# A change to a kernel

A Trainium2 kernel in raw Bass. Each change is traced through the code before it is run; then its result is given, and at the end why.

## The inputs

From the reference program:

~~~python
kernel_name = 'mk_audio_tower_d4_tok_audfeat1024_r4_0fc6c4'
~~~

The reference program's inputs, by name, type and shape:

~~~text
x: float32 [32, 375, 80]
L0_tok_W1: float32 [640, 256]
L0_tok_b1: float32 [256]
L0_tok_W2: float32 [256, 256]
L0_tok_b2: float32 [256]
L0_tok_gamma: float32 [256]
L0_tok_beta: float32 [256]
L0_attn_ln_g: float32 [256]
L0_attn_ln_b: float32 [256]
L0_attn_w_qkv: float32 [768, 256]
L0_attn_b_qkv: float32 [768]
L0_attn_w_ent: float32 [1, 256]
L0_attn_b_ent: float32 [1]
L0_attn_w_out: float32 [256, 256]
L0_attn_b_out: float32 [256]
L0_ffn_weight_int8: int8 [256, 256]
L0_ffn_weight_scale: float32 [256, 1]
L0_ffn_bias: float32 [256]
L1_attn_Wqkv: float32 [256, 768]
L1_attn_bqkv: float32 [768]
L1_attn_Wproj: float32 [256, 256]
L1_attn_bproj: float32 [256]
L1_ffn_w_freq_real: float32 [256, 256]
L1_ffn_w_freq_imag: float32 [256, 256]
L1_ffn_bias: float32 [256]
L2_attn_w_attn: float32 [256, 768]
L2_attn_w_proj: float32 [256, 256]
L2_attn_lambda_q1: float32 [8]
L2_attn_lambda_q2: float32 [8]
L2_attn_lambda_k1: float32 [8]
L2_attn_lambda_k2: float32 [8]
L2_attn_gamma: float32 [16]
L2_ffn_Wr: float32 [256, 8]
L2_ffn_W1: float32 [8, 256, 1024]
L2_ffn_W2: float32 [8, 1024, 256]
L3_attn_W_in: float32 [256, 1024]
L3_attn_conv_w: float32 [512, 4]
L3_attn_conv_b: float32 [512]
L3_attn_W_x: float32 [512, 48]
L3_attn_W_dt: float32 [16, 512]
L3_attn_b_dt: float32 [512]
L3_attn_A_log: float32 [512, 16]
L3_attn_D: float32 [512]
L3_attn_W_out: float32 [512, 256]
L3_attn_gamma: float32 [256]
L3_attn_beta: float32 [256]
L3_ffn_gw1: float32 [64, 256]
L3_ffn_gb1: float32 [64]
L3_ffn_gw2: float32 [8, 64]
L3_ffn_gb2: float32 [8]
L3_ffn_qWm: float32 [256, 256]
L3_ffn_qU: float32 [8, 256, 16]
L3_ffn_qS: float32 [8, 16]
L3_ffn_qV: float32 [8, 16, 256]
L3_ffn_qb: float32 [256]
L3_ffn_kWm: float32 [256, 256]
L3_ffn_kU: float32 [8, 256, 16]
L3_ffn_kS: float32 [8, 16]
L3_ffn_kV: float32 [8, 16, 256]
L3_ffn_kb: float32 [256]
L3_ffn_vWm: float32 [256, 256]
L3_ffn_vU: float32 [8, 256, 16]
L3_ffn_vS: float32 [8, 16]
L3_ffn_vV: float32 [8, 16, 256]
L3_ffn_vb: float32 [256]
L3_ffn_oWm: float32 [256, 256]
L3_ffn_oU: float32 [8, 256, 16]
L3_ffn_oS: float32 [8, 16]
L3_ffn_oV: float32 [8, 16, 256]
L3_ffn_ob: float32 [256]
~~~

## The kernel

This version passes the check below. Parts that the changes do not touch are left out, as marked.

~~~python
import math
from contextlib import ExitStack
import numpy as np
import concourse.bass as bass
from concourse import mybir
F32 = mybir.dt.float32
BF16 = mybir.dt.bfloat16
I8 = mybir.dt.int8
I32 = mybir.dt.int32
U32 = mybir.dt.uint32
ACT = mybir.ActivationFunctionType
ALU = mybir.AluOpType
AX = mybir.AxisListType
P = 128
B = 32
FRAMES, BANDS = 375, 80
STRIDE, WINDOW = 4, 8
T = 93
D = 256
DC = D // P
GU = 4
G = B // GU
# ... lines 23 to 26 left out
class Chain:
    def __init__(self, eng, sem, base=0):
        self.eng, self.sem, self.base = eng, sem, base
    def link(self, ins):
        self.base = self.base + 1
        ins.then_inc(self.sem, 1)
        self.eng.wait_ge(self.sem, self.base)
class Scope:
    def __init__(self, nc, name):
        self.nc, self.name, self.stack, self.semaphores = nc, name, ExitStack(), []
# ... lines 37 to 43 left out
    def sb(self, name, shape, dt=F32):
        return self.stack.enter_context(self.nc.sbuf_tensor(f"{self.name}_{name}", shape, dt))
    def ps(self, name, shape, dt=F32):
        return self.stack.enter_context(self.nc.psum_tensor(f"{self.name}_{name}", shape, dt))
    def sem(self, name):
        self.semaphores.append(self.nc.alloc_semaphore(f"{self.name}_{name}"))
        return self.semaphores[-1]
def constants(nc, top, shared):
    shared["ident"] = ident = top.sb("ident", [P, P])
# ... lines 53 to 60 stand in the diff
            @block.gpsimd
            def _(pool):
                pool.memset(ident[:, :], 0.0).then_inc(filled, 1)
                pool.memset(minus_half[:, :], -0.5).then_inc(filled, 1)
                pool.memset(blank[:, :], 0.0).then_inc(filled, 1)
                pool.wait_ge(filled, 3)
                pool.affine_select(out=ident[:, :], in_=ident[:, :], compare_op=ALU.not_equal, fill=1.0, base=0,
                                   pattern=[[-1, P]], channel_multiplier=1).then_inc(filled, 1)
# ... lines 69 to 73 left out
def tokenizer(nc, shared, dram):
    hidden, ident, minus_half = shared["hidden"], shared["ident"], shared["minus_half"]
    BLOCK = STRIDE * BANDS
    NBLK = T + 1
    rows = [P, P, BLOCK - 2 * P]
    with Scope(nc, "tok") as s:
# ... lines 80 to 86 left out
        stat = s.sb("stat", [P, DC, G, 6])
# ... lines 88 to 106 left out
        with nc.Block() as block:
# ... lines 108 to 174 left out
            def _(dve):
                with dve.Fori(0, G) as g:
                    for c in range(DC):
                        dve.wait_ge(second_relu, 2 * g + c + 1)
                        dve.bn_stats(stat[:, c, g, :], hid2[:, c, bass.ds(g * GT, GT)]).then_inc(step, 1)
                dve.wait_ge(step, 2 * G)
                steps = Chain(dve, step, 2 * G)
                for c in range(DC):
                    steps.link(dve.bn_aggr(agg[:, c, :], stat[:, c, :, :]))
# ... lines 184 to 188 left out
                dve.tensor_tensor(fold[:, 3, :], cols[:, 3, :], fold[:, 0, :], ALU.subtract).then_inc(folded, 1)
                with dve.Fori(0, G) as g:
                    for u in range(GU):
                        dve.wait_ge(turned, 4 * g + u + 1)
                        dve.tensor_copy(hidden[0:T, 4 * g + u, :], pst[0:T, u % 2, 0:D]).then_inc(placed, 1)
                        measure_dve(dve, shared, 4 * g + u, placed, 4 * g + u + 1)
            @block.gpsimd
            def _(pool):
# ... lines 197 to 209 stand in the diff
        self.spread = s.sem(prefix + "spread")
        self.rooted = s.sem(prefix + "rooted")
        self.normed = s.sem(prefix + "normed")
        self.turned = s.sem(prefix + "turned")
        self.xT_ready = s.sem(prefix + "xT_ready")
def norm_statistics_dve(dve, n, source, eps, first_only=False):
    if not n.known:
        with dve.Fori(0, G) as g:
            for u in range(GU):
                dve.bn_stats(n.stat[0:T, GU * g + u, :], source[0:T, GU * g + u, :]).then_inc(n.measured, 1)
        dve.wait_ge(n.measured, B)
    mean_e, m2_e, mean_o, m2_o = (n.stat[0:T, :, k] for k in (1, 2, 4, 5))
# ... lines 222 to 224 left out
    dve.tensor_tensor(t[1], mean_e, mean_o, ALU.subtract).then_inc(n.step, 1)
    dve.tensor_tensor(t[2], m2_e, m2_o, ALU.add).then_inc(n.step, 1)
    steps.base = 3
    dve.wait_ge(n.step, 3)
    dve.tensor_scalar(n.mean[0:T, :], t[0], 0.5, None, ALU.mult).then_inc(n.step, 1)
# ... lines 230 to 234 left out
def measure_dve(dve, shared, b, added, count):
    dve.wait_ge(added, count)
    dve.bn_stats(shared["stat"][0:T, b, :], shared["hidden"][0:T, b, :])
def norm_root_pool(pool, n, minus_half):
    pool.wait_ge(n.spread, 1)
    for part in (slice(0, GU), slice(GU, B)):
        pool.tensor_tensor(n.rstd[0:T, part], n.tmp[0:T, 0, part], minus_half[0:T, part], ALU.pow).then_inc(n.rooted, 1)
def norm_group_dve(dve, n, g, source, rounds=0):
# ... lines 243 to 247 left out
    for u in range(GU):
        b = GU * g + u
        dve.tensor_scalar(n.xn[0:T, u, :], source[0:T, b, :], n.mean[0:T, bass.ds(b, 1)], n.rstd[0:T, bass.ds(b, 1)],
                          ALU.subtract, ALU.mult).then_inc(n.normed, 1)
# ... lines 252 to 261 left out
def norm_group_act(act, n, g, banks, scale=None, shift=None):
    act.wait_ge(n.turned, GU * g + GU)
    for c in range(DC):
        act.activation(n.xT[:, c, :], banks[:, c, 0:GT], ACT.Identity,
                       bias=0.0 if shift is None else shift[:, c:c + 1],
                       scale=1.0 if scale is None else scale[:, c:c + 1]).then_inc(n.xT_ready, 1)
class Attention:
    def __init__(self, s, maps, causal, exp_scale):
# ... lines 270 to 279 left out
        self.only = s.sb("only", [P, self.variants])
# ... lines 281 to 283 left out
        self.split = s.sb("split", [P, self.split_width], BF16)
# ... lines 285 to 298 left out
        self.const_ready = s.sem("att_const")
# ... lines 300 to 338 left out
def attention_constants_pool(pool, a):
# ... lines 340 to 342 left out
    pool.memset(a.split[:, :], 0.0).then_inc(a.const_ready, 1)
    pool.wait_ge(a.const_ready, 4)
    for part in range(2):
        pool.affine_select(out=a.sel[:, :, :], in_=a.sel[:, :, :], compare_op=ALU.not_equal, fill=1.0,
                           base=-part * a.maps, pattern=[[-1, a.maps], [0, T]],
                           channel_multiplier=1).then_inc(a.const_ready, 1)
        pool.wait_ge(a.const_ready, 5 + part)
    if a.causal:
# ... lines 351 to 363 left out
        if a.merged:
            pool.affine_select(out=a.sel[:, :, :], in_=a.sel[:, :, :], compare_op=ALU.not_equal, fill=1.0,
                               base=-2 * a.maps, pattern=[[0, a.maps], [-1, T]],
                               channel_multiplier=1).then_inc(a.const_ready, 1)
def attention_constants_dve(dve, a, ident):
    rows = ident[:, :].rearrange("p (h v e) -> p v h e", h=2, v=a.variants)
# ... lines 370 to 377 left out
def attention_pool(pool, a, root=None):
# ... lines 379 to 381 left out
    def cut(b, buf, c):
# ... lines 383 to 386 left out
        pool.tensor_copy(a.k[:, buf, c, :], a.k_all[:, c, bass.ds(b * T, T)]).then_inc(a.cut_ready, 1)
# ... lines 388 to 405 left out
def attention_pe(pe, a, ident, ident16, w_out, before_out=None, extra_out=None):
# ... lines 407 to 483 left out
    def utterance(b, buf, first, last, second=False):
# ... lines 485 to 500 left out
    pe.wait_ge(a.v_ready if a.v_gated is None else a.v_gated, B)
# ... lines 502 to 531 left out
def attention_dve(dve, a, steps, contexts, add, finish=None, shared=None):
# ... lines 533 to 537 left out
    def split(b):
        dve.wait_ge(a.maxed, 2 + (b + 1) * a.units)
        dve.tensor_copy(a.split[0:T, 0:a.maps], a.negmax[0:T, :]).then_inc(a.half_split, 1)
        dve.wait_ge(a.half_split, b + 1)
        dve.tensor_tensor(a.split[0:T, a.maps:2 * a.maps], a.negmax[0:T, :], a.split[0:T, 0:a.maps],
                          ALU.subtract).then_inc(a.split_ready, 1)
        dve.wait_ge(a.split_ready, b + 1)
# ... lines 545 to 583 left out
class GroupSteps:
    def __init__(self, eng, sem, base, per):
        self.eng, self.sem, self.base, self.per = eng, sem, base, per
# ... lines 587 to 589 left out
    def link(self, ins):
        self.n += 1
        ins.then_inc(self.sem, 1)
        self.eng.wait_ge(self.sem, self.g * self.per + (self.base + self.n))
    def end(self):
        assert self.n == self.per, (self.n, self.per)
def load_rows(eng, tile, vector, sem, rows=T):
# ... lines 597 to 619 left out
def queries_keys_act(act, a, g, q_bias, k_bias):
    for kept, bank, done, ready, bias in ((a.q_all, a.ps_s, a.q_done, a.q_ready, q_bias),
                                          (a.k_all, a.ps_t, a.k_done, a.k_ready, k_bias)):
        for m in range(DC):
            act.wait_ge(done, DC * g + m + 1)
            act.activation(kept[:, m, bass.ds(g * GT, GT)], bank[:, m, 0:GT], ACT.Identity,
                           bias=0.0 if bias is None else bias[:, m:m + 1]).then_inc(ready, 1)
def gated_attention(nc, shared, dram):
    hidden, ident, ident16, minus_half = (shared[k] for k in ("hidden", "ident", "ident16", "minus_half"))
    TEMPERATURE, OUT_SCALE, EPS, EPS2 = 0.1, 0.1, 1e-5, 1e-6
    with Scope(nc, "gattn") as s:
# ... lines 631 to 641 left out
        summed = s.sb("summed", [P, D])
# ... lines 643 to 646 left out
        with nc.Block() as block:
# ... lines 648 to 691 left out
            def _(dve):
# ... lines 693 to 741 left out
                def add(b):
                    dve.wait_ge(a.out_done, b + 1)
                    dve.tensor_tensor(summed[0:T, :], a.ps_g[0:T, 0, 0:D], o_bias[0:T, :], ALU.add).then_inc(a.biased, 1)
# ... lines 745 to 749 left out
def quantised_linear(nc, shared, dram):
    hidden, ident, ident16, minus_half = (shared[k] for k in ("hidden", "ident", "ident16", "minus_half"))
    TE = T + 1
    with Scope(nc, "quant") as s:
# ... lines 754 to 771 left out
        with nc.Block() as block:
# ... lines 773 to 779 left out
            def _(pool):
# ... lines 781 to 783 left out
                pool.partition_all_reduce(most[:, 1:2], most[:, 0:1], P, bass.bass_isa.ReduceOp.max).then_inc(most_ready, 1)
# ... lines 785 to 813 left out
            def _(dve):
                norm_statistics_dve(dve, n, hidden, 1e-5)
                with dve.Fori(0, G) as g:
                    for u in range(GU):
                        b = GU * g + u
                        dve.tensor_scalar(x1[0:T, b, :], hidden[0:T, b, :], n.mean[0:T, bass.ds(b, 1)],
                                          n.rstd[0:T, bass.ds(b, 1)], ALU.subtract, ALU.mult).then_inc(x1_ready, 1)
# ... lines 821 to 836 left out
                def quantise(g):
# ... lines 838 to 844 left out
                    dve.tensor_scalar(xq[0:T, :, :], x, ROUND, None, ALU.subtract).then_inc(rounded, 1)
                def group(g, last):
# ... lines 847 to 853 left out
                    dve.tensor_tensor(y, y, bias[0:T, :].unsqueeze(1).broadcast_to(wide), ALU.add).then_inc(added, 1)
# ... lines 855 to 861 left out
def frequency_linear(nc, shared, dram):
    hidden, ident, minus_half = (shared[k] for k in ("hidden", "ident", "minus_half"))
    with Scope(nc, "freq") as s:
# ... lines 865 to 867 left out
        back = s.sb("back", [P, 2, DC, D])
# ... lines 869 to 872 left out
        summed = s.sb("summed", [P, 2, D])
        ps_t = s.ps("turned", [P, 2, 512])
        ps_y = s.ps("product", [P, 2, 512])
        w_loaded, prepared, fold_done, fold_ready, y_done, step, added = (
            s.sem(k) for k in ("w_loaded", "prepared", "fold_done", "fold_ready", "y_done", "step", "added"))
        with nc.Block() as block:
# ... lines 879 to 889 left out
            def _(act):
                act.wait_ge(w_loaded, 80)
                act.activation(minus_sin[:, :, :], dft[:, 1, :, :], ACT.Copy, scale=-1.0).then_inc(prepared, 1)
                act.activation(back[:, 0, :, :], dft[:, 0, :, :], ACT.Copy, scale=1.0 / D).then_inc(prepared, 1)
                act.activation(back[:, 1, :, :], dft[:, 1, :, :], ACT.Copy, scale=-1.0 / D).then_inc(prepared, 1)
# ... lines 895 to 900 left out
                with act.Fori(0, G) as g:
                    act.wait_ge(y_done, GU * g)
                    norm_group_act(act, n, g, ps_t)
            @block.tensor
            def _(pe):
# ... lines 906 to 925 left out
                def group(g, last):
                    pe.wait_ge(n.xT_ready, 2 * g + 2)
                    for u in range(GU):
# ... lines 929 to 937 left out
                        mm.then_inc(y_done, 1)
                over_groups(pe, group)
            @block.vector
            def _(dve):
# ... lines 942 to 945 left out
                def group(g, last):
# ... lines 947 to 949 left out
                    for u in range(GU):
                        dve.wait_ge(y_done, GU * g + u + 1)
# ... lines 952 to 962 left out
def layer1_attention(nc, shared, dram):
    hidden, ident, ident16, minus_half = (shared[k] for k in ("hidden", "ident", "ident16", "minus_half"))
    TP = 96
    qkv = nc.dram_tensor("qkv_rows", (B, 3, TP, D), F32, kind="Internal").ap()
    with Scope(nc, "rattn") as s:
# ... lines 968 to 971 left out
        rows = s.sb("rows", [P, 2, 3, D])
# ... lines 973 to 975 left out
        summed = s.sb("summed", [P, D])
        in_loaded, out_loaded, rows_clear, y_done, y_copied = (
            s.sem(k) for k in ("in_loaded", "out_loaded", "rows_clear", "y_done", "y_copied"))
# ... lines 979 to 982 left out
        with nc.Block() as block:
            @block.sync
            def _(sync):
# ... lines 986 to 1001 left out
                def group(g, j, last):
                    for u in range(GU):
                        sync.wait_ge(y_copied, 2 * GU * g + (2 * u + 2))
# ... lines 1005 to 1016 left out
            def _(act):
                def turned(kept, done, ready, g):
                    for m in range(DC):
                        act.wait_ge(done, DC * g + (m + 1))
                        act.activation(kept[:, m, bass.ds(g * GT, GT)], a.ps_t[:, m, 0:GT], ACT.Copy).then_inc(ready, 1)
                def group(g, j, last):
                    if g >= 2:
                        turned(a.q_all, a.q_done, a.q_ready, g - 2)
                    if not last:
                        act.wait_ge(y_done, GU * (g + 1))
# ... lines 1027 to 1036 left out
            def _(pe):
# ... lines 1038 to 1050 left out
                def group(g, j, last):
                    pe.wait_ge(n.xT_ready, 2 * g + 2)
                    for u in range(GU):
                        if u == GU - 1 and not last:
                            norm_group_pe(pe, n, g + 1, a.ps_s, ident)
                        if GU * g + u >= 2:
                            pe.wait_ge(y_copied, 2 * (GU * g + u - 1))
# ... lines 1058 to 1061 left out
                        mm.then_inc(y_done, 1)
# ... lines 1063 to 1073 left out
                pe.wait_ge(y_copied, 2 * B)
# ... lines 1075 to 1077 left out
            def _(dve):
# ... lines 1079 to 1089 left out
                def group(g, j, last):
                    if not last:
                        norm_group_dve(dve, n, g + 1, hidden)
                    for u in range(GU):
                        dve.wait_ge(y_done, GU * g + u + 1)
                        if GU * g + u >= 2:
                            dve.wait_ge(stored[u % 2], 32 * g + 16 * (u // 2))
                        dve.tensor_tensor(rows[0:T, u % 2, 0:2, :].rearrange("p a d -> p (a d)"), product(u, 0, 2 * D),
                                          bias[0:T, 0:2 * D], ALU.add).then_inc(y_copied, 1)
                        dve.tensor_tensor(rows[0:T, u % 2, 2, :], product(u, 1, D), bias[0:T, 2 * D:],
                                          ALU.add).then_inc(y_copied, 1)
# ... lines 1101 to 1108 left out
                def context(b, buf):
                    outputs = a.ps_o[0:T, buf, 0:HEADS * (HD + 1)].rearrange("p (h e) -> p h e", h=HEADS)
                    steps.link(dve.reciprocal(a.rden[0:T, 0, :], outputs[:, :, HD]))
                    steps.link(dve.tensor_tensor(a.ctx[0:T, buf, :].rearrange("p (h e) -> p h e", h=HEADS),
                                                 outputs[:, :, 0:HD],
                                                 a.rden[0:T, 0, :].unsqueeze(2).broadcast_to([T, HEADS, HD]), ALU.mult))
# ... lines 1115 to 1117 left out
                def add(b):
                    dve.wait_ge(a.out_done, b + 1)
                    dve.tensor_tensor(summed[0:T, :], a.ps_g[0:T, 0, 0:D], o_bias[0:T, :], ALU.add).then_inc(a.biased, 1)
                    dve.wait_ge(a.biased, b + 1)
                    dve.tensor_tensor(hidden[0:T, b, :], hidden[0:T, b, :], summed[0:T, :], ALU.add).then_inc(a.added, 1)
                dve.wait_ge(a.const_ready, attention_constants_ready(a))
                attention_dve(dve, a, steps, contexts, add, shared=shared)
def differential_attention(nc, shared, dram):
    hidden, ident, ident16, minus_half = (shared[k] for k in ("hidden", "ident", "ident16", "minus_half"))
    LAMBDA_INIT, EPS = 0.8 - 0.6 * math.exp(0.0), 1e-5
    MAPS = 2 * HEADS
    with Scope(nc, "dattn") as s:
        n = Norm(s, shared["stat"])
# ... lines 1131 to 1140 left out
        sent_clear = s.sem("sent_clear")
        LOADS = 6 + P // HD
        with nc.Block() as block:
            @block.sync
            def _(sync):
                sync.dma_start(w_qkv[:, :, :], dram["L2_attn_w_attn"].rearrange("(c p) n -> p c n", p=P)).then_inc(w_loaded, 16)
                sync.dma_start(w_out[:, :, :], dram["L2_attn_w_proj"].rearrange("(c p) n -> p c n", p=P)).then_inc(w_loaded, 16)
# ... lines 1148 to 1154 stand in the diff
                sync.wait_ge(sent_clear, 16)
            @block.gpsimd
            def _(pool):
                norm_root_pool(pool, n, minus_half)
                attention_constants_pool(pool, a)
# ... lines 1160 to 1238 left out
def choose_two_dve(dve, s, steps, score, score2d, rows, wide_shape, restart, work, chosen):
    top, hit, rank, first = work["top"], work["hit"], work["rank"], work["first"]
    flat = lambda x: x[rows, :, :].rearrange("p b e -> p (b e)")
    left = score
    for k in range(2):
        steps.link(dve.tensor_reduce(top[rows, :], left[rows, :, :], AX.X, ALU.max))
        steps.link(dve.tensor_tensor(hit[rows, :, :], left[rows, :, :],
                                     top[rows, :].unsqueeze(2).broadcast_to(wide_shape), ALU.is_equal))
        steps.link(dve.tensor_tensor_scan(flat(rank), flat(restart), flat(hit), 0.0, ALU.mult, ALU.add))
        steps.link(dve.scalar_tensor_tensor(first[k][rows, :, :], rank[rows, :, :], 1.0, hit[rows, :, :],
                                            ALU.is_equal, ALU.mult))
# ... lines 1250 to 1254 left out
def choice_buffers(s, sets, experts):
    work = {k: s.sb(f"choice_{k}", [P, sets, experts]) for k in ("hit", "rank", "left", "first0", "first1")}
    work["first"] = [work["first0"], work["first1"]]
    work["top"] = s.sb("choice_top", [P, sets])
    return work
def split_products(pe, out, w, x, start, stop):
    (w_high, w_low), (x_high, x_low) = w, x
    pe.matmul(out, w_high, x_high, start=start, stop=False)
    pe.matmul(out, w_high, x_low, start=False, stop=False)
    return pe.matmul(out, w_low, x_high, start=False, stop=stop)
EXPERTS, FFN = 8, 1024
# ... lines 1266 to 1271 stand in the diff
        w1 = s.sb("w1", [P, 2, EXPERTS, DC, FFN], BF16)
        w2 = s.sb("w2", [P, 2, EXPERTS, FC, D], BF16)
# ... lines 1274 to 1280 stand in the diff
    hidden, ident, minus_half, sent = (shared[k] for k in ("hidden", "ident", "minus_half", "sent"))
# ... lines 1282 to 1289 stand in the diff
        chosen = s.sb("chosen", [P, B, E])
        restart = s.sb("restart", [P, B, E])
        restart_e = s.sb("restart_e", [P, E, B])
        total = s.sb("total", [P, 2, B])
        lower = s.sb("lower", [P, T])
        ones = s.sb("ones", [P, T])
        count = s.sb("count", [P, 5, E])
        tile_at = s.sb("tile_at", [P, 3, TILES])
        reached = s.sb("reached", [P, TILES, E])
# ... lines 1299 to 1302 left out
        names = ("router_loaded const_ready routed logits_ready step prob_in prob_exp chosen_ready ranked slots_ready "
                 "high_ready low_ready rows_ready").split()
        sem = {k: s.sem(k) for k in names}
        (router_loaded, const_ready, routed, logits_ready, step, prob_in, prob_exp, chosen_ready, ranked, slots_ready,
         high_ready, low_ready, rows_ready) = (sem[k] for k in names)
        stage_loaded = [s.sem(f"stage_loaded{j}") for j in range(STAGES)]
        rows_sent = [s.sem(f"rows_sent{j}") for j in range(SENDING)]
# ... lines 1310 to 1315 left out
        with nc.Block() as block:
# ... lines 1317 to 1328 left out
                                       ).then_inc(stage_loaded[at], 16)
            @block.gpsimd
            def _(pool):
                pool.memset(restart[:, :, :], 1.0).then_inc(const_ready, 1)
                pool.memset(restart_e[:, :, :], 1.0).then_inc(const_ready, 1)
# ... lines 1334 to 1340 stand in the diff
                                   pattern=[[1, T]], channel_multiplier=-1).then_inc(const_ready, 1)
# ... lines 1342 to 1351 stand in the diff
            @block.scalar
            def _(act):
                def high(k):
                    act.wait_ge(stage_loaded[k % STAGES], 16 * (k // STAGES + 1))
# ... lines 1356 to 1386 left out
            def _(dve):
                norm_statistics_dve(dve, n, hidden, 1e-5, True)
                norm_group_dve(dve, n, 0, hidden)
                def low(k):
                    dve.wait_ge(high_ready, k + 1)
                    dve.tensor_tensor(weights(k, 1), stage[:, k % STAGES, :], weights(k, 0), ALU.subtract).then_inc(low_ready, 1)
# ... lines 1393 to 1405 left out
                dve.tensor_tensor(logits[rows, :, :], logits[rows, :, :], total[rows, 0, :].unsqueeze(2).broadcast_to(wide),
                                  ALU.subtract).then_inc(prob_in, 1)
# ... lines 1408 to 1410 left out
                steps.link(dve.tensor_tensor(prob[rows, :, :], prob[rows, :, :],
                                             total[rows, 1, :].unsqueeze(2).broadcast_to(wide), ALU.mult))
# ... lines 1413 to 1423 left out
                steps.link(dve.tensor_tensor(before, upto, held, ALU.subtract))
                steps.link(dve.tensor_scalar(x, upto[:, :, B - 1], 1.0 / ROWS, 0.5 - 0.5 / ROWS, ALU.mult, ALU.add))
                steps.link(dve.tensor_scalar(x, x, ROUND, None, ALU.add))
                steps.link(dve.tensor_scalar(tiles, x, ROUND, None, ALU.subtract))
                steps.link(dve.tensor_tensor_scan(ends, ones[rows, 0:E], tiles, 0.0, ALU.mult, ALU.add))
                steps.link(dve.tensor_tensor(x, ends, tiles, ALU.subtract))
                steps.link(dve.tensor_scalar(first_slot, x, float(ROWS), None, ALU.mult))
                steps.link(dve.tensor_tensor(before, before, first_slot.unsqueeze(2).broadcast_to([T, E, B]), ALU.add))
# ... lines 1432 to 1434 left out
                for k in range(2):
# ... lines 1436 to 1438 left out
                    dve.tensor_copy(slot[rows, k, :], total[rows, k, :]).then_inc(slots_ready, 1)
                    steps.link(dve.tensor_tensor(restart[rows, :, :], one_hot, prob[rows, :, :], ALU.mult))
                    steps.link(dve.tensor_reduce(share[rows, k, :], restart[rows, :, :], AX.X, ALU.add))
                tile_one, tile_number, tile_expert = (tile_at[0:1, k, :] for k in range(3))
                steps.link(dve.tensor_tensor_scan(tile_number, tile_one, tile_one, 0.0, ALU.mult, ALU.add))
                steps.link(dve.tensor_tensor(reached[0:1, :, :], tile_number.unsqueeze(2).broadcast_to([1, TILES, E]),
                                             count[0:1, 2, :].unsqueeze(1).broadcast_to([1, TILES, E]), ALU.is_gt))
                steps.link(dve.tensor_reduce(tile_expert, reached[0:1, :, :], AX.X, ALU.add))
                steps.link(dve.tensor_scalar(tile_expert, tile_expert, float(E - 1), None, ALU.min))
                steps.link(dve.tensor_copy(expert[0:1, :], tile_expert))
                dve.wait_ge(n.turned, B)
# ... lines 1450 to 1477 stand in the diff
        rows_of = lambda dram_rows, t: dram_rows[bass.ds(t * ROWS, ROWS), :].rearrange("(h p) d -> p h d", p=P)
        def over_tiles(eng, body):
            for t in range(2):
                body(t, t, False)
            with eng.Fori(1, (TILES - 1) // 2) as i:
                for j in range(2):
                    body(2 * i + j, j, False)
            body(TILES - 1, (TILES - 1) % 2, True)
        def later(t, first):
            return not isinstance(t, int) or t >= first
        with nc.Block() as block:
            @block.sync
            def _(sync):
# ... lines 1491 to 1518 stand in the diff
                    act.wait_ge(x_turned, t + 1)
                    if later(t, 2):
                        act.wait_ge(h_done, BANKS * (t - 1))
                    act.activation(x_part[:, j, 0, :, :], ps_x[:, j, :, :], ACT.Copy).then_inc(x_high, 1)
                def tile(t, j, last):
                    for q in range(BANKS):
                        act.wait_ge(h_done, BANKS * t + (q + 1))
                        if later(t, 1) or q >= 2:
                            act.wait_ge(act_low, BANKS * t + (q - 1))
                        if later(t, 2):
                            act.wait_ge(y_done, t - 1)
                        act.activation(gelu[:, q % 2, :, :], ps_h[:, q, :, :], ACT.Gelu)
                        act.activation(act1[:, j, 0, PER * q:PER * (q + 1), :], ps_h[:, q, :, :], ACT.Gelu).then_inc(act_high, 1)
                        if q == BANKS - 2 and not last:
                            take(t + 1, 1 - j)
                take(0, 0)
                over_tiles(act, tile)
            @block.tensor
            def _(pe):
                def turn(t, j):
                    pe.wait_ge(x_loaded[j], 8 * (t - j) + 16)
                    if later(t, 2):
                        pe.wait_ge(x_low, t - 1)
                    for c in range(DC):
                        for h in range(HALVES):
                            mm = pe.transpose(ps_x[:, j, c, h * P:(h + 1) * P], x_in[:, j, h, c * P:(c + 1) * P], ident[:, :])
                    mm.then_inc(x_turned, 1)
                def into_hidden(t, j):
                    e = pe.value_load(expert[0:1, bass.ds(t, 1)], min_val=0, max_val=EXPERTS - 1)
                    pe.wait_ge(x_low, t + 1)
                    for q in range(BANKS):
                        if later(t, 1):
                            pe.wait_ge(act_high, BANKS * t + (q + 1 - BANKS))
                        for f in range(PER * q, PER * (q + 1)):
                            for c in range(DC):
                                mm = split_products(pe, ps_h[:, q, f % PER, :],
                                                    [w1[:, part, bass.ds(e, 1), c, f * P:(f + 1) * P].rearrange("p a f -> p (a f)")
                                                     for part in range(2)],
                                                    [x_part[:, j, part, c, :] for part in range(2)], c == 0, c == DC - 1)
                        mm.then_inc(h_done, 1)
                def out_of_hidden(t, j):
                    e = pe.value_load(expert[0:1, bass.ds(t, 1)], min_val=0, max_val=EXPERTS - 1)
                    if later(t, 1):
                        pe.wait_ge(y_copied, t)
                    for h in range(HALVES):
                        for f in range(FC):
                            if h == 0 and f % PER == 0:
                                pe.wait_ge(act_low, BANKS * t + (f // PER + 1))
                            mm = split_products(pe, ps_y[:, j, h, :], [act1[:, j, part, f, h * P:(h + 1) * P] for part in range(2)],
                                                [w2[:, part, bass.ds(e, 1), f, :].rearrange("p a n -> p (a n)") for part in range(2)],
                                                f == 0, f == FC - 1)
                    mm.then_inc(y_done, 1)
                def tile(t, j, last):
                    into_hidden(t, j)
                    if not last:
                        turn(t + 1, 1 - j)
                    if later(t, 1):
                        out_of_hidden(t - 1, 1 - j)
                turn(0, 0)
                over_tiles(pe, tile)
                out_of_hidden(TILES - 1, (TILES - 1) % 2)
            @block.vector
            def _(dve):
# ... lines 1582 to 1592 stand in the diff
                        dve.wait_ge(act_high, BANKS * t + (q + 1))
                        at = slice(PER * q, PER * (q + 1))
                        dve.tensor_tensor(act1[:, j, 1, at, :], gelu[:, q % 2, :, :], act1[:, j, 0, at, :],
                                          ALU.subtract).then_inc(act_low, 1)
                        if q == BANKS - 2 and not last:
                            take(t + 1, 1 - j)
# ... lines 1599 to 1612 stand in the diff
                measure_dve(dve, shared, B - 1, summed, 2 * B)
def over_pairs(eng, body):
    with eng.Fori(0, G // 2 - 1) as i:
        for j in range(2):
            body(2 * i + j, j, False)
# ... lines 1618 to 1630 left out
def state_space(nc, shared, dram):
    hidden, ident, minus_half = (shared[k] for k in ("hidden", "ident", "minus_half"))
    CH, N, TAPS, RANK = 512, 16, 4, 16
    CC = CH // P
    ROWS = RANK + 2 * N
    RING, BUFS = 3, 4
# ... lines 1637 to 1639 left out
    ARTANH = [float(x) for x in fit.convert(kind=np.polynomial.Polynomial).coef]
    with Scope(nc, "ssm") as s:
        n = Norm(s, shared["stat"])
        w_in = s.sb("w_in", [P, DC, 2 * CH])
        w_tap = s.sb("w_tap", [P, TAPS, DC, CH])
        w_x = s.sb("w_x", [P, CC, ROWS])
# ... lines 1646 to 1660 left out
        two = s.sb("two", [P, 1])
# ... lines 1662 to 1682 left out
        sem = {k: s.sem(k) for k in names}
# ... lines 1684 to 1697 left out
        with nc.Block() as block:
            @block.sync
            def _(sync):
# ... lines 1701 to 1708 left out
                def store(g, j):
                    sync.wait_ge(dbc_ready, g + 1)
                    sync.dma_start(scratch[bass.ds(g, 1), :, :].rearrange("g r t -> (g r) t"),
                                   dbc[RANK:RANK + N, j, :]).then_inc(dbc_stored, 16)
# ... lines 1713 to 1727 left out
            def _(pool):
# ... lines 1729 to 1735 left out
                pool.affine_select(out=pick[:, :, :], in_=pick[:, :, :], compare_op=ALU.not_equal, fill=1.0, base=-(RANK + N),
                                   pattern=[[-1, N], [0, P]], channel_multiplier=1).then_inc(const_ready, 1)
# ... lines 1738 to 1759 left out
            def _(act):
# ... lines 1761 to 1765 left out
                def evacuate(g, j, m):
# ... lines 1767 to 1775 left out
                    elif use == "dbc":
                        used(act, c_ready, N * (g - 1))
                        used(act, dbc_stored, 16 * (g - 1))
                        act.activation(dbc[:, j, :], ps_m[0:ROWS, 0:GT], ACT.Copy).then_inc(misc_read, 1)
# ... lines 1780 to 1809 left out
                def group(g, j, last):
                    act.wait_ge(delta_ready, g + 1)
                    for k in range(N):
                        for c in range(CC):
                            act.wait_ge(scanned, CC * N * g + (8 + max(CC * k + c - (RING - 1), 0)))
# ... lines 1815 to 1904 left out
            def _(dve):
# ... lines 1906 to 1943 left out
                def epilogue(g, j):
# ... lines 1945 to 1956 left out
                    mean, apart, both = (ragg[0:T, k, :] for k in range(3))
# ... lines 1958 to 1982 left out
                def group(g, j, last):
                    started = not (isinstance(g, int) and g == 0)
                    for k in range(N):
# ... lines 1986 to 1994 left out
                        dve.tensor_tensor(hC[:, k % 2, :, :], state[:, k % 2, :, :],
                                          ps_c[:, 0:GT].unsqueeze(1).broadcast_to([P, CC, GT]), ALU.mult).then_inc(hc_ready, 1)
# ... lines 1997 to 2021 left out
def expert_attention(nc, shared, dram):
    hidden, ident, ident16, minus_half = (shared[k] for k in ("hidden", "ident", "ident16", "minus_half"))
    E, R, GH = 8, 16, 64
    Q, K, V, O = range(4)
    with Scope(nc, "eattn") as s:
# ... lines 2027 to 2052 left out
        summed = s.sb("summed", [P, D])
# ... lines 2054 to 2060 left out
        with nc.Block() as block:
# ... lines 2062 to 2095 left out
            def _(act):
# ... lines 2097 to 2118 left out
                def ranks_out(b):
                    act.wait_ge(down_o_done, b + 1)
                    act.activation(ranks_o[:, :], a.ps_g[:, 1, 0:T], ACT.Copy,
                                   scale=gated[:, O, bass.ds(b, 1)]).then_inc(a.ranks_ready, 1)
# ... lines 2123 to 2187 left out
            def _(dve):
# ... lines 2189 to 2201 left out
                dve.tensor_scalar(score[rows, 0, :], score[rows, 0, :], total[rows, 0:1], None, ALU.subtract).then_inc(gate_in, 1)
# ... lines 2203 to 2212 left out
                base = steps.base
# ... lines 2214 to 2234 left out
                def add(b):
                    dve.wait_ge(a.out_done, b + 1)
                    dve.tensor_tensor(summed[0:T, :], a.ps_g[0:T, 0, 0:D], o_bias[0:T, :], ALU.add).then_inc(a.biased, 1)
                    dve.wait_ge(a.biased, b + 1)
                    dve.tensor_tensor(hidden[0:T, b, :], hidden[0:T, b, :], summed[0:T, :], ALU.add).then_inc(a.added, 1)
# ... lines 2240 to 2245 left out
        shared = {"hidden": top.sb("hidden", [P, B, D])}
# ... lines 2247 to 2263 left out
        U, V, S = (out[f"L3_ffn_{p}{m}"] for m in "UVS")
# ... lines 2265 to 2286 left out
    return run(nc, [arrays], core_ids=[0]).results[0]["out"]
~~~

## The check

Each version is built for the chip and then run in the instruction-level simulator with its race detector on. The run must end, and the outputs must be finite and agree with the reference within bounds. A version can fail by a data race, a semaphore race, a deadlock, NaN or inf, wrong values, a read of memory that it has not written, or a refusal by the build. The simulator fills memory that was never written with NaN and refuses most reads of bytes that still belong to an earlier tile. The race detector takes semaphore waits and drains, with what follows from them, as order. Queue order serves between TensorE's matmuls and transposes, except in the row-tile case below; on another engine it does not order a compute instruction's write after an earlier compute instruction's read, whatever the distance. It also counts as data races, when nothing orders them, two engines on one PSUM bank and 32-partition quadrant, reads included; two matmuls from different row tiles of one tiling mode into one bank and quadrant; and two Pool instructions in which different Q7 cores both read or both write the same 16 partitions, the cores being counted from each operand's start partition. A wait on an engine's compute instruction covers its earlier compute instructions. Most reads of SBUF or PSUM bytes last written under another tensor's name are refused, padding included.

## Change 1, to the kernel above

~~~diff
--- before.py
+++ after.py
@@ -53,8 +53,8 @@
     shared["ident16"] = ident16 = top.sb("ident16", [P, P], BF16)
     shared["minus_half"] = minus_half = top.sb("minus_half", [P, B])
     shared["stat"] = top.sb("stat", [P, B, 6])
-    shared["blank"] = blank = top.sb("blank", [P, D])
-    shared["sent"] = nc.dram_tensor("moe_sent", (TILES * ROWS, D), F32, kind="Internal").ap()
+    shared["blank"] = blank = top.sb("blank", [P, SENT])
+    shared["sent"] = nc.dram_tensor("moe_sent", (TILES * ROWS, SENT), F32, kind="Internal").ap()
     with Scope(nc, "const") as s:
         filled = s.sem("filled")
         with nc.Block() as block:
@@ -197,13 +197,13 @@
                 pool.wait_ge(shifted, 1)
                 pool.tensor_tensor(fold[:, 1, :], fold[:, 0, :], minus_half[:, 0:DC], ALU.pow).then_inc(rooted, 1)
 class Norm:
-    def __init__(self, s, stat=None, prefix=""):
+    def __init__(self, s, stat=None, prefix="", xn=None):
         self.known = stat is not None
         self.stat = stat if self.known else s.sb(prefix + "stat", [P, B, 6])
         self.tmp = s.sb(prefix + "stat_tmp", [P, 4, B])
         self.mean = s.sb(prefix + "mean", [P, B])
         self.rstd = s.sb(prefix + "rstd", [P, B])
-        self.xn = s.sb(prefix + "xn", [P, GU, D])
+        self.xn = s.sb(prefix + "xn", [P, GU, D]) if xn is None else xn
         self.xT = s.sb(prefix + "xT", [P, DC, GT])
         self.measured = s.sem(prefix + "measured")
         self.step = s.sem(prefix + "norm_step")
@@ -1148,7 +1148,7 @@
                 for k, name in enumerate(("q1", "k1", "q2", "k2")):
                     load_rows(sync, lam[0:T, k, :], dram[f"L2_attn_lambda_{name}"], w_loaded)
                 sync.dma_start(shared["sent"].rearrange("(a p) d -> p a d", p=P),
-                               shared["blank"][:, :].unsqueeze(1).broadcast_to([P, TILES * HALVES, D])).then_inc(sent_clear, 16)
+                               shared["blank"][:, :].unsqueeze(1).broadcast_to([P, TILES * HALVES, SENT])).then_inc(sent_clear, 16)
                 for k in range(P // HD):
                     sync.dma_start(gamma[k * HD:(k + 1) * HD, 0:1], dram["L2_attn_gamma"].rearrange("(e a) -> e a", a=1)
                                    ).then_inc(w_loaded, 16)
@@ -1266,6 +1266,7 @@
 FC = FFN // P
 HALVES = 2
 ROWS = HALVES * P
+SENT = D + 4
 TILES = (2 * B * T + EXPERTS * (ROWS - 1)) // ROWS
 def mixture(nc, shared, dram):
     with Scope(nc, "moe") as s:
@@ -1274,7 +1275,7 @@
         slot = s.sb("slot", [P, 2, B], U32)
         share = s.sb("share", [P, 2, B])
         expert = s.sb("expert", [P, TILES], I32)
-        back = nc.dram_tensor("moe_back", (TILES * ROWS, D), F32, kind="Internal").ap()
+        back = nc.dram_tensor("moe_back", (1 + 2 * B * T, D), F32, kind="Internal").ap()
         dispatch(nc, shared, dram, w1, w2, slot, share, expert)
         expert_tiles(nc, shared, w1, w2, slot, share, expert, back)
 def dispatch(nc, shared, dram, w1, w2, slot, share, expert):
@@ -1282,8 +1283,10 @@
     E = EXPERTS
     JOBS, STAGES, SENDING = 4 * E, 4, GU
     with Scope(nc, "route") as s:
-        n = Norm(s, shared["stat"])
+        sent_rows = s.sb("sent_rows", [P, SENDING, 2, SENT])
+        n = Norm(s, shared["stat"], xn=sent_rows[:, :, 0, 0:D])
         w_router = s.sb("w_router", [P, DC, E])
+        home = s.sb("home", [P, B, 2])
         stage = s.sb("stage", [P, STAGES, FFN])
         logits = s.sb("logits", [P, B, E])
         prob = s.sb("prob", [P, B, E])
@@ -1334,7 +1337,10 @@
                 pool.memset(lower[:, :], 1.0).then_inc(const_ready, 1)
                 pool.memset(ones[:, :], 1.0).then_inc(const_ready, 1)
                 pool.memset(tile_at[:, 0, :], 1.0).then_inc(const_ready, 1)
-                pool.wait_ge(const_ready, 5)
+                pool.memset(sent_rows[:, :, :, D:], 0.0).then_inc(const_ready, 1)
+                pool.iota(home[:, :, :], [[2 * T, B], [1, 2]], base=1, channel_multiplier=2,
+                          allow_small_or_imprecise_dtypes=True).then_inc(const_ready, 1)
+                pool.wait_ge(const_ready, 7)
                 pool.memset(restart[:, :, 0:1], 0.0).then_inc(const_ready, 1)
                 pool.memset(restart_e[:, :, 0:1], 0.0).then_inc(const_ready, 1)
                 pool.affine_select(out=lower[:, :], in_=lower[:, :], compare_op=ALU.is_ge, fill=0.0, base=-1,
@@ -1342,10 +1348,10 @@
                 norm_root_pool(pool, n, minus_half)
                 pool.wait_ge(slots_ready, 2)
                 for b in range(B):
-                    pool.wait_ge(rows_ready, b + 1)
+                    pool.wait_ge(rows_ready, 2 * b + 2)
                     for k in range(2):
                         pool.indirect_dma_start(sent, bass.IndirectOffsetOnAxis(slot[0:T, k, b:b + 1], 0),
-                                                n.xn[0:T, b % SENDING, :], None, bounds_check=TILES * ROWS - 1
+                                                sent_rows[0:T, b % SENDING, k, :], None, bounds_check=TILES * ROWS - 1
                                                 ).then_inc(rows_sent[b % SENDING], 16)
                 for at in range(SENDING):
                     pool.wait_ge(rows_sent[at], 32 * B // SENDING)
@@ -1450,28 +1456,30 @@
                 for b in range(B):
                     if b >= SENDING:
                         dve.wait_ge(rows_sent[b % SENDING], 32 * (b // SENDING))
-                    dve.tensor_scalar(n.xn[rows, b % SENDING, :], hidden[rows, b, :], n.mean[rows, b:b + 1], n.rstd[rows, b:b + 1],
-                                      ALU.subtract, ALU.mult).then_inc(rows_ready, 1)
+                    dve.tensor_copy(sent_rows[rows, b % SENDING, :, D], home[rows, b, :]).then_inc(rows_ready, 1)
+                    dve.tensor_scalar(sent_rows[rows, b % SENDING, :, 0:D], hidden[rows, b, :].unsqueeze(1).broadcast_to([T, 2, D]),
+                                      n.mean[rows, b:b + 1], n.rstd[rows, b:b + 1], ALU.subtract, ALU.mult).then_inc(rows_ready, 1)
                     if G + 2 + b < JOBS:
                         low(G + 2 + b)
                 dve.wait_ge(low_ready, JOBS)
 def expert_tiles(nc, shared, w1, w2, slot, share, expert, back):
     hidden, ident, sent = (shared[k] for k in ("hidden", "ident", "sent"))
     BANKS, PER = 4, FC // 4
-    RING = 8
+    RING = 6
     with Scope(nc, "tiles") as s:
-        x_in = s.sb("x_in", [P, 2, HALVES, D])
+        x_in = s.sb("x_in", [P, 2, HALVES, SENT])
+        home = s.sb("home", [P, 4, HALVES], U32)
         x_part = s.sb("x_part", [P, 2, 2, DC, ROWS], BF16)
         gelu = s.sb("gelu", [P, 2, PER, ROWS])
         act1 = s.sb("act1", [P, 2, 2, FC, ROWS], BF16)
         y = s.sb("y", [P, 2, HALVES, D])
-        got = s.sb("got", [P, RING, D])
+        got = s.sb("got", [P, RING, 2, D])
         ps_x = s.ps("xturned", [P, 2, DC, ROWS])
         ps_h = s.ps("hidden", [P, BANKS, PER, ROWS])
         ps_y = s.ps("product", [P, 2, HALVES, D])
-        names = "x_turned x_high x_low h_done act_high act_low y_done y_copied summed".split()
+        names = "x_turned x_high x_low home_ready h_done act_high act_low y_done y_copied summed".split()
         sem = {k: s.sem(k) for k in names}
-        x_turned, x_high, x_low, h_done, act_high, act_low, y_done, y_copied, summed = (sem[k] for k in names)
+        x_turned, x_high, x_low, home_ready, h_done, act_high, act_low, y_done, y_copied, summed = (sem[k] for k in names)
         x_loaded = [s.sem(f"x_loaded{j}") for j in range(2)]
         y_stored = [s.sem(f"y_stored{j}") for j in range(2)]
         got_loaded = [s.sem(f"got_loaded{j}") for j in range(RING)]
@@ -1491,28 +1499,28 @@
                 def load(t, j):
                     if later(t, 2):
                         sync.wait_ge(x_turned, t - 1)
+                        sync.wait_ge(home_ready, t - 1)
                     sync.dma_start(x_in[:, j, :, :], rows_of(sent, t)).then_inc(x_loaded[j], 16)
-                def store(t, j):
-                    sync.wait_ge(y_copied, t + 2)
-                    sync.dma_start(rows_of(back, t), y[:, j, :, :]).then_inc(y_stored[j], 16)
                 load(0, 0)
                 load(1, 1)
-                for t in range(TILES):
-                    if t < TILES - 2:
-                        load(t + 2, t % 2)
-                    if t:
-                        store(t - 1, (t - 1) % 2)
-                store(TILES - 1, (TILES - 1) % 2)
+                for t in range(TILES - 2):
+                    load(t + 2, t % 2)
+                for j in range(2):
+                    sync.wait_ge(y_stored[j], 16 * HALVES * ((TILES + 1 - j) // 2))
+                for b in range(B):
+                    if b >= RING:
+                        sync.wait_ge(summed, 2 * (b - RING) + 2)
+                    sync.dma_start(got[0:T, b % RING, :, :].rearrange("p k d -> p (k d)"),
+                                   back[1 + 2 * b * T:1 + 2 * (b + 1) * T, :].rearrange("(p k) d -> p (k d)", k=2)
+                                   ).then_inc(got_loaded[b % RING], 16)
             @block.gpsimd
             def _(pool):
-                for j in range(2):
-                    pool.wait_ge(y_stored[j], 16 * ((TILES + 1 - j) // 2))
-                for m in range(2 * B):
-                    if m >= RING:
-                        pool.wait_ge(summed, m - RING + 1)
-                    pool.indirect_dma_start(got[0:T, m % RING, :], None, back,
-                                            bass.IndirectOffsetOnAxis(slot[0:T, m % 2, m // 2:m // 2 + 1], 0),
-                                            bounds_check=TILES * ROWS - 1).then_inc(got_loaded[m % RING], 16)
+                for t in range(TILES):
+                    pool.wait_ge(home_ready, t + 1)
+                    pool.wait_ge(y_copied, t + 2)
+                    for h in range(HALVES):
+                        pool.indirect_dma_start(back, bass.IndirectOffsetOnAxis(home[:, t % 4, h:h + 1], 0), y[:, t % 2, h, :], None,
+                                                bounds_check=2 * B * T).then_inc(y_stored[t % 2], 16)
             @block.scalar
             def _(act):
                 def take(t, j):
@@ -1582,11 +1590,14 @@
                 dve.sem_inc(y_copied, 1)
                 def take(t, j):
                     dve.wait_ge(x_high, t + 1)
+                    if t >= 4:
+                        dve.wait_ge(y_stored[j], 16 * HALVES * (t // 2 - 1))
+                    dve.tensor_copy(home[:, t % 4, :], x_in[:, j, :, D]).then_inc(home_ready, 1)
                     dve.tensor_tensor(x_part[:, j, 1, :, :], ps_x[:, j, :, :], x_part[:, j, 0, :, :], ALU.subtract).then_inc(x_low, 1)
                 def keep(t, j):
                     dve.wait_ge(y_done, t + 1)
                     if later(t, 2):
-                        dve.wait_ge(y_stored[j], 8 * (t - j))
+                        dve.wait_ge(y_stored[j], 16 * HALVES * (t // 2))
                     dve.tensor_copy(y[:, j, :, :], ps_y[:, j, :, :]).then_inc(y_copied, 1)
                 def tile(t, j, last):
                     for q in range(BANKS):
@@ -1599,14 +1610,15 @@
                     if later(t, 1):
                         keep(t - 1, 1 - j)
                 take(0, 0)
-                over_tiles(dve, tile)
+                for t in range(TILES):
+                    tile(t, t % 2, t == TILES - 1)
                 keep(TILES - 1, (TILES - 1) % 2)
                 for m in range(2 * B):
                     b, k = m // 2, m % 2
-                    dve.wait_ge(got_loaded[m % RING], 16 * (m // RING + 1))
+                    dve.wait_ge(got_loaded[b % RING], 16 * (b // RING + 1))
                     if k:
                         dve.wait_ge(summed, m)
-                    dve.scalar_tensor_tensor(hidden[0:T, b, :], got[0:T, m % RING, :], share[0:T, k, b:b + 1], hidden[0:T, b, :],
+                    dve.scalar_tensor_tensor(hidden[0:T, b, :], got[0:T, b % RING, k, :], share[0:T, k, b:b + 1], hidden[0:T, b, :],
                                              ALU.mult, ALU.add).then_inc(summed, 1)
                     if k == 0 and b:
                         measure_dve(dve, shared, b - 1, summed, m)
~~~

### Trace

1. The diff, in order.
   - `blank` and the DRAM `sent` widen from D=256 to `SENT`=260.
   - `Norm` may take its `xn` from outside.
   - The clearing DMA widens to SENT.
   - `SENT = D + 4` is defined.
   - `back` becomes (1+2·32·93, D) = 5953 rows.
   - `sent_rows` [P,4,2,260] and `home` [P,32,2] appear in the route scope, and `xn` is a view of `sent_rows`.
   - Pool gains a memset and an iota, so its wait goes from 5 to 7.
   - `rows_ready` counts two per utterance, and the scatter source is `sent_rows[..., k, :]`.
   - In the tiles scope, `x_in` widens, a U32 `home` [P,4,2] appears, `got` becomes [P,6,2,D] and `home_ready` is new.
   - Sync loses the stores and gains plain reads of `back`. Pool scatters `y` into `back`.
   - DVE `take` writes `home`, `keep` waits on new counts, the DVE loop is unrolled, and the final sum indexes `got` by b and k.

2. Names and clearing. `SENT` is a module global read only when `constants` runs, as `TILES` already was. `blank[:, :]` is memset in full at its new width. `broadcast_to([P, 62, SENT])` matches `sent`, viewed as (62·128)×260. So every byte of `sent` is zero before the scatters, column D included. Other users of `blank`, if any, are in left-out lines.

3. Pool constants. Five memsets, the `sent_rows` memset and the iota make 7, and `wait_ge(const_ready, 7)` needs all of them. The two `0:1` memsets and the affine_select then bring the count to 10, where it was 8. Does a consumer still wait for 8? Those waits are in left-out lines. The printed order does give this: `norm_root_pool` follows the constants on Pool, and DVE calls `norm_group_dve`, whose tensor_scalar reads `n.rstd`, before the router arithmetic. That helper's wait on `rooted` lies in left-out lines, but `rstd` has no other writer. A wait on it covers Pool's earlier instructions, so by then all ten increments have landed, and PE follows through `normed`. No printed line shows a hole.

4. The iota gives 1 + 2p + 186b + k in fp32. Its maximum over p≤92, b≤31, k≤1 is 1+184+5766+1 = 5952, exact in fp32. All Pool operands start at partition 0, so each Q7 core keeps its own partitions.

5. `xn` as a view. `sent_rows` is allocated before `Norm`, and `sent_rows[:, :, 0, 0:D]` has shape [P,4,256], indexed as before. The Pool memset touches only columns D to 259, disjoint from `xn`. Before the send loop, `dve.wait_ge(n.turned, B)` stands, so PE's reads of `xn` are finished.

6. Send loop. At b=0 the DVE copy puts home into column D (count 1) and the tensor_scalar fills both k copies (count 2). Pool waits for 2 and issues two scatters, +32 on `rows_sent[0]`. At b=4 DVE waits for 32, which both scatters meet. At b=31 it waits for 32·7=224 on `rows_sent[3]`, after seven utterances there. Columns D+1 to D+3 come from the memset. The output [93,2,256] matches the broadcast input. The slot indices are unchanged and the bounds check stays at TILES·ROWS−1.

7. Loads. TILES = (5952+2040)//256 = 31. `load(t)` waits `x_turned` and `home_ready` at t−1, meaning PE and DVE have both finished with tile t−2 in that half of `x_in`. The transposes read only columns below 256. DVE's read of `x_in[..., D]` follows `x_high`, which follows `x_turned`, which follows PE's wait on `x_loaded`.

8. The `home` ring. `take(t)` runs inside `tile(t-1)`. At t=4 it waits `y_stored[0]` for 32·1, tile 0's two scatters. Those need `y_copied` 2, reached by `keep(0)` in tile 1, so no cycle forms. At t=30 it waits for 32·14=448, covering even tiles 0 to 26; tile 26 used slot 2, which is also 30%4. Can tile 28 add to that count early? `keep(28)` comes after `take(30)` inside tile 29, so Pool cannot have issued it. No other increments can meet the wait.

9. `keep(t)` waits 32·(t//2): t=2 gives 32 and t=30 gives 480, fifteen earlier even tiles. `y` is therefore not overwritten under a scatter. PE's `y_copied` waits keep their numbers. Unrolling DVE passes ints, as `if t >= 4` needs.

10. Pool scatter. Tile t waits `home_ready` t+1 and `y_copied` t+2; the leading `sem_inc` makes `keep(0)` give 2. The index is a [P,1] U32 column and the source is all 128 written rows of `y`. An index of at most 5952 passes the bound.

11. Duplicates. Padding slots carry home 0, so many rows go to `back` row 0, within one DMA and between the two halves of a tile with no wait. The Trainium skill, on DMA, says a repeated scatter index leaves one writer's data. Does anyone read row 0? Sync's first read begins at `1 + 2*b*T` = 1, so its contents never matter. Whether the detector resolves indirect destinations to rows is not shown. It cannot have counted the whole tensor, because the two scatters to `sent` at each b were unordered in the passing code. This remains a risk of B.

12. Read back. Sync waits `y_stored[0]` for 32·16 and `y_stored[1]` for 32·15, matching 16 even and 15 odd tiles, so all rows have landed. Row 1+2(bT+p)+k is written by token p, choice k, and `(p k) d -> p (k d)` reads the same layout. Real homes are unique and number 5952, so every read row has been written.

13. `got` ring. b=6 waits `summed` 2, both uses of b=0; b=31 waits 52, both uses of b=25. DVE waits 16·(b//6+1). Each slot has one DMA in flight.

14. Space in the tiles scope, per partition.
    - x_in 4160, home 32, x_part 4096, gelu 4096, act1 16384, y 4096, got 12288: 45152.
    - w1 and w2: 131072. hidden: 32768.
    - ident 512, ident16 256, minus_half 128, stat 768, blank 1040, slot 256, share 256, expert 124: 3340.
    - Sum: 212332, against about 212,800 (about 208 KiB). It fits by about 500 bytes, if left-out lines allocate nothing more at the top.

    The route scope grows by 4224+256 bytes. Its printed tensors come to about 41.7 KB, leaving near 4 KB. Its left-out allocations prevent a total.

15. Weighing. Every printed count closes, and indices and layouts agree. The riskiest new access is the repeated write of `back` row 0, harmless because reads start at row 1. The ring of `home` closes by `16 * HALVES * (t // 2 - 1)`. Remaining doubts are the detector's view of row 0, the tight space, and left-out users of `blank` and `const_ready`. The forecast is a pass.

Verdict before the run: it passes the check (chance of passing: 71 in 100).

### Result

The version failed with a data race.

~~~text
RaceCondition: Single-core race (core 0)
WRITE(moe_back) without proper synchronization with prior op WRITE(moe_back) that updates tiles_y_stored1 to 16, but this WRITE only waited on tiles_y_stored1 >= 0 since its last clear or decrement (138 increments before that are not counted). Both are SDMA packets (numbered per (queue, engine) ring, over the whole run, in the order their producers registered them): prior is packets on SWDGE queue 0 (qPoolDynamic) engines 3,4,5,6,7,8,9,10,11,12,13,14,15 (#66 on engine 0); current is packets on SWDGE queue 0 (qPoolDynamic) engines 0,1,2,3,4,5,6,7,8,9,10,11,12,13,14,15 (#67 on engine 0): the two [cut]
Prior Instruction I-7729 :  PL DMACopy out=[dt.float32@moe_back_set:[[256, 5953], [1, 256]]] in=[dt.float32@tiles_y_set+512:[[1024, 128], [1, 256]], dt.uint32@tiles_home_set+2:[[8, 128], [1, 1]], R[Pool_val_5952_7727]] queue=qPoolDynamic mode=Copy oob_is_err=True cce_op=AluOpType.bypass single_packet=False ant_dge_precooked=False  update:S[tiles_y_stored1]+=16
Current Instruction I-7732 :  PL DMACopy out=[dt.float32@moe_back_set:[[256, 5953], [1, 256]]] in=[dt.float32@tiles_y_set+768:[[1024, 128], [1, 256]], dt.uint32@tiles_home_set+3:[[8, 128], [1, 1]], R[Pool_val_5952_7730]] queue=qPoolDynamic mode=Copy oob_is_err=True cce_op=AluOpType.bypass single_packet=False ant_dge_precooked=False  update:S[tiles_y_stored1]+=16
~~~

## Trying a fix

Step 11 found it: I-7729 and I-7732 are tile 1's two scatters, both reaching row 0 of `moe_back`, and the second waited only for `tiles_y_stored1` >= 0. The repair must order every scatter after the previous one's full count; a Pool wait in the loop does so across tiles too.

~~~diff
--- before.py
+++ after.py
@@ -1522,4 +1522,5 @@
                         pool.indirect_dma_start(back, bass.IndirectOffsetOnAxis(home[:, t % 4, h:h + 1], 0), y[:, t % 2, h, :], None,
                                                 bounds_check=2 * B * T).then_inc(y_stored[t % 2], 16)
+                        pool.wait_ge(y_stored[t % 2], 16 * (HALVES * (t // 2) + h + 1))
             @block.scalar
             def _(act):
~~~

Each scatter now starts after the previous one has landed, so writes of row 0 by different DMAs are ordered. The waits reach 512 on even tiles and 480 on odd ones, matching the existing totals, and form no cycle. Repeated row 0 inside one DMA remains; the message names two DMAs, which suggests that such repeats are accepted. A fault in the later read back could still show. Chance of passing: 86 in 100.

The patched version passed the check.

The run confirms that two separate scatters no longer race on `moe_back`. The printed message names no row, but row 0 is the only one that two scatters share, since real homes are unique. The read back showed no second fault; the patched version was not run on a chip. The wait cures the race but gives up all overlap between scatters. Row 0 still repeats inside single DMAs, which the check let pass. "must order every scatter" is too strong: scatters that share no row need no order, so distinct rows for padding, with `back` and its bound made larger to hold them, should also do.

## Why change 1 failed

The deciding rule is the check's: unordered writes to the same memory are a race, whether or not the bytes are read. Before the change Sync stored each tile with `rows_of(back, t)`, rows that no other tile wrote.

On a chip the output is unharmed: Sync reads from `back[1 + 2 * b * T`, never row 0, and by the Trainium skill on DMA a repeated plain-copy row merely keeps one writer's data.

The trace in hindsight. Step 11 reached the pair: "many rows go to `back` row 0, within one DMA and between the two halves of a tile with no wait". It then closed it with "its contents never matter", which answers for values but not for the race detector. It also left open whether destinations are resolved to rows, although its own argument about `sent` had shown that unordered scatters to different rows pass, so the whole tensor is not what is compared.

The clash was certain from printed numbers: 31·256 = 7936 slots less 5952 real rows leaves 1984 padding rows. An unused tile pads both halves. With none unused, eight experts must hold all 1984, while padding confined to one half each gives at most 1024. So some tile has zeros in both halves under any routing.

Step 15 repeated the error by ranking row 0 as "harmless". The counts of steps 8, 9 and 12 hold, and the patched version adds no tensor to step 14's sum.

To carry over. When a scatter sends unused rows to one dummy row, count which separately issued DMAs hold such rows and look for a wait between them: this check reports the write pair even if the dummy row is never read.
